# A change to a kernel

A Trainium2 kernel in raw Bass. Each change is traced through the code before it is run; then its result is given, and at the end why.

## The inputs

The reference program's inputs, by name, type and shape:

~~~text
L0_attn_x: float32 [4, 1024, 128]
L0_attn_w_down_q: float32 [64, 128]
L0_attn_w_down_kv: float32 [64, 128]
L0_attn_w_up_q: float32 [1024, 64]
L0_attn_w_up_k: float32 [1024, 64]
L0_attn_w_up_v: float32 [1024, 64]
L0_attn_w_out: float32 [128, 1024]
L0_attn_ln_scale: float32 [128]
L0_attn_ln_bias: float32 [128]
L0_ffn_router_kernel_DE: float32 [128, 8]
L0_ffn_kernel_gating_EDF: float32 [8, 128, 256]
L0_ffn_kernel_up_EDF: float32 [8, 128, 256]
L0_ffn_kernel_down_EFD: float32 [8, 256, 128]
~~~

## The kernel

This version passes the check below. Parts that the changes do not touch are left out, as marked.

~~~python
from contextlib import ExitStack
from itertools import count
import numpy as np
import concourse.bass as bass
from concourse import mybir
F32 = mybir.dt.float32
F32R = mybir.dt.float32r
F16 = mybir.dt.float16
BF16 = mybir.dt.bfloat16
U32 = mybir.dt.uint32
ALU = mybir.AluOpType
ACT = mybir.ActivationFunctionType
AX = mybir.AxisListType.X
P = 128
B, S, D = 4, 1024, 128
H, DH = 16, 64
E, F = 8, 256
LN_EPS = 1e-5
ROPE_BASE = 10000.0
SCALE = 1.0 / 8.0
TILES = S // P
HALF = 512
CHUNKS = S // HALF
PAIRS = H // 2
STEPS = 16
FT = F // P
VW = 130
VLO = VW - DH
WBLOCKS = 5
LAST = PAIRS * B - 1
EXPERT_UNITS = CHUNKS * E
TURNS = EXPERT_UNITS * FT
ROUTE_TURNS = (22, 24, 25, 26, 27, 28, 29, 30)
SPLIT_LAG = 2
DOWN_LAG = 4
HALF_TILES = HALF // P
ROUTE = 17
FEED = ([("proj", a, c, swap) for a in range(2) for c in range(CHUNKS) for swap in range(2)]
        + [("value", 0, c, 0) for c in range(CHUNKS)]
        + [("max", 0, t, c) for t in range(TILES) for c in range(CHUNKS)]
        + [("max", 1, 0, c) for c in range(CHUNKS)] + [("turn", 0, 0, 0)]
        + [("max", 1, t, c) for t in range(1, TILES) for c in range(CHUNKS)] + [("turn", 1, 0, 0)])
NFEED = len(FEED)
FEED_AT = {job: n for n, job in enumerate(FEED)}
ATTN = [("attn", 0, c, 0) for c in range(CHUNKS)]
OUT = [("out", 0, c, 0) for c in range(CHUNKS)]
FEED_IN = {0: FEED[0:3], 1: FEED[3:6], 2: FEED[6:8], 3: FEED[8:10], 4: FEED[10:12], 5: FEED[12:16], 6: FEED[16:18],
           7: FEED[18:22], 8: FEED[22:24], 9: FEED[24:27], 10: FEED[27:30], 11: FEED[30:33], 12: FEED[33:36],
           13: FEED[36:39], 14: FEED[39:43], 15: FEED[43:44]}
FINISH_IN = {6: ATTN, 8: OUT}
SCORE_BANKS, JOB_BANKS = 3, 3
KEY_TILES = 2 * STEPS
WEIGHTS_STEP, WOUT_STEP = 4, 12
POOL_STEPS = (4, 6, 7, 8, 10, 11, 12, 14)
DVE_STEPS = tuple(s for s in range(STEPS) if s not in POOL_STEPS)
LAG = 2
def jobs_in(step, feeds, finishes):
    return (FINISH_IN.get(step, []) if finishes else []) + (FEED_IN.get(step, []) if feeds else [])
IN_ORDER = [job for step in range(STEPS) for job in jobs_in(step, True, True)]
BANK_OF = {job: n % JOB_BANKS for n, job in enumerate(IN_ORDER)}
def low_parts_done(step):
    own = POOL_STEPS if step % STEPS in POOL_STEPS else DVE_STEPS
    return own is POOL_STEPS, len(own) * (step // STEPS) + own.index(step % STEPS) + 1
def program(nc, x, w_pairs, w_out, w_down, ln_scale, ln_bias, router, w_gate, w_up, w_dn,
            rope_cos, rope_sin, identity, expert_rows, expert_ids, out):
    with ExitStack() as ctx:
        def sb(name, shape, dt=F32, where=ctx):
            return where.enter_context(nc.sbuf_tensor(name, shape, dt))
        def sem(name):
            return ctx.enter_context(nc.semaphore(name))
        psum = ctx.enter_context(nc.psum_tensor("psum", [P, 8, HALF], F32))
        score_ps = [psum[:, i] for i in range(SCORE_BANKS)]
        bank = [psum[:, SCORE_BANKS + i] for i in range(JOB_BANKS)]
        outacc = psum[:, 6:8]
        latent_ps = [psum[:, 2 * i:2 * i + 2] for i in range(2)]
        turn_ps = psum[:, 4:6]
        gate_ps = [psum[:, i] for i in range(2)]
        up_ps = [psum[:, 2 + i] for i in range(2)]
        wrow_ps = psum[:, 4]
        down_ps = psum[:, 5]
        side_ps = [psum[:, 6 + i] for i in range(2)]
        def flat(t):
            return t.rearrange("p a n -> p (a n)")
        ident = sb("ident", [P, P])
        eps = sb("eps", [P, 1])
        spare = sb("spare", [P, 16])
        raw_two = sb("raw_two", [P, 2 * E * F])
        x_front = raw_two[:].rearrange("p (t d) -> p t d", d=D)
        oacc = sb("oacc", [D, B, S])
        moments_x = sb("moments_x", [P, B * TILES, 2])
        rstd_x = sb("rstd_x", [P, B * TILES])
        stats = sb("stats", [P, TILES, 6])
        moments = sb("moments", [P, TILES, 2])
        sdev = sb("sdev", [P, TILES])
        rstd = sb("rstd", [P, TILES])
        with ExitStack() as phase:
            def sb1(name, shape, dt=F32):
                return sb(name, shape, dt, phase)
            cos_sb = sb1("cos_sb", [P, S])
# ... lines 100 to 117 left out
            k_ones = [sb1(f"k_ones{h}", [DH + 2, S], F32R) for h in range(2)]
            row_max = [sb1(f"row_max{h}", [P, CHUNKS, TILES]) for h in range(2)]
            max_all = [sb1(f"max_all{h}", [P, TILES]) for h in range(2)]
            max_parts = [sb1(f"max_parts{h}", [P, 2 * TILES], F32R) for h in range(2)]
            max_turned = [sb1(f"max_turned{h}", [2 * TILES, P], F32R) for h in range(2)]
            probs = [sb1(f"probs{i}", [P, 2, HALF]) for i in range(4)]
# ... lines 124 to 199 left out
        wo_in, wo_hi_done, wo_done = sem("wo_in"), sem("wo_hi_done"), sem("wo_done")
        aux_ready, aux_taken = sem("aux_ready"), sem("aux_taken")
        out_ready, out_taken, aT_hi_done = sem("out_ready"), sem("out_taken"), sem("aT_hi_done")
        rope_sum, qk_hi_done, qk_lo_done = sem("rope_sum"), sem("qk_hi_done"), sem("qk_lo_done")
        both_in = [sem("both_in0"), sem("both_in1")]
        score_in = [sem("score_in0"), sem("score_in1")]
        max_whole = sem("max_whole")
        max_hi, max_split = sem("max_hi"), sem("max_split")
        rows_put = [sem("rows_put0"), sem("rows_put1")]
        scores_ready, probs_done = sem("scores_ready"), sem("probs_done")
        lo_dve, lo_pool = sem("lo_dve"), sem("lo_pool")
        pv_done, o_copied, o_recip, o_added, o_done = (
            sem("pv_done"), sem("o_copied"), sem("o_recip"), sem("o_added"), sem("o_done"))
# ... lines 213 to 234 left out
        def batch_of(t, b):
            return t[:, bass.ds(b * TILES, TILES), :]
        def in_dram(t, b):
            return t[bass.ds(b, 1)].rearrange("b (t p) d -> p (b t) d", p=P)
        @block.sync
        def _(sp):
# ... lines 241 to 244 left out
            def load_weights(pair):
                sp.dma_start(w_raw[:], w_pairs[bass.ds(pair, 1)].rearrange("a p c n -> p (a c) n")).then_inc(raw_in, 16)
                sp.dma_start(wo_raw[:], w_out[bass.ds(pair, 1)].rearrange("a p n -> (a p) n")).then_inc(wo_in, 16)
            load_weights(0)
            def put(dst, src, h, signal):
                sp.dma_start(dst.bitcast(F32), src[h * DH:(h + 1) * DH, :].bitcast(F32)).then_inc(signal, 16)
            def feed(n, par, first):
# ... lines 252 to 260 left out
                for h in range(2):
# ... lines 262 to 264 left out
                    put(k_ones[h][0:DH, :], rot[1], h, score_in[h])
                    sp.wait_ge(aux_taken, n * NFEED + (FEED_AT[("turn", h, 0, 0)] + 1))
                    for part in range(2):
                        sp.dma_start(q_max[h][DH + part:DH + part + 1, :].bitcast(F32),
# ... lines 269 to 294 left out
        def _(pe):
            def free(n, m, before):
                if before in ATTN:
                    pe.wait_ge(out_taken, 4 * m + (ATTN.index(before) + 1))
                elif before in OUT:
                    pe.wait_ge(out_taken, 4 * m + (OUT.index(before) + 3))
                elif before is not None:
                    pe.wait_ge(aux_taken, n * NFEED + (FEED_AT[before] + 1))
            def feed_job(n, b, bank, which):
                kind, a, t, c = which
                if kind == "proj":
                    for w in (w_hi, w_lo):
                        mm = pe.matmul(bank, w[:, 2 * a + c, :], c_both[a][b][:, t * HALF:(t + 1) * HALF],
                                       start=w is w_hi, stop=w is w_lo)
                elif kind == "value":
                    for i in range(HALF // P):
                        for w in (w_hi, w_lo):
                            k0 = t * HALF + i * P
                            mm = pe.matmul(bank[:, i * P:(i + 1) * P], c_both[1][b][:, k0:k0 + P], w[:, 4, :],
                                           start=w is w_hi, stop=w is w_lo)
                elif kind == "max":
                    if which == ("max", 0, 0, 0):
                        pe.wait_ge(qk_hi_done, 2 * n + 2)
                    rows = slice(a * DH, (a + 1) * DH)
                    mm = pe.matmul(bank, qk_hi[0][rows, t * P:(t + 1) * P], qk_hi[1][rows, c * HALF:(c + 1) * HALF],
                                   start=True, stop=True)
                else:
                    pe.wait_ge(max_split, 2 * n + (a + 1))
                    mm = pe.transpose(bank[0:2 * TILES, 0:P], max_parts[a][:].bitcast(F32), ident[:])
                mm.then_inc(aux_ready, 1)
            def turn_attention(m, bank, c):
                pe.wait_ge(o_done, m * 4 + (3 + c))
                for t in range(HALF // P):
                    mm = pe.transpose(bank[:, t * P:(t + 1) * P], attn[:, c * (HALF // P) + t, :], ident[:])
                mm.then_inc(out_ready, 1)
            def project_out(m, bank, c):
                pe.wait_ge(out_taken, 4 * m + (c + 1))
                for k, (w, a) in enumerate(((wo_hi, aT_hi), (wo_lo, aT_hi), (wo_hi, aT_lo))):
                    mm = pe.matmul(bank, w[:], a[:, c * HALF:(c + 1) * HALF], start=k == 0, stop=k == 2)
                mm.then_inc(out_ready, 1)
            def score(g, par, s, i, first):
                h, qh, kp = s // 8, s % 8 // 4, s % 4
                tile = 2 * s + i
                at = tile % SCORE_BANKS
                if tile >= SCORE_BANKS:
                    pe.wait_ge(probs_done, g * KEY_TILES + (tile - SCORE_BANKS + 1))
                elif not first:
                    pe.wait_ge(probs_done, g * KEY_TILES - ((KEY_TILES - 1 - at) % SCORE_BANKS))
                if i == 0 and s % 8 == 0:
                    pe.wait_ge(both_in[h], 64 * g + 64)
                    pe.wait_ge(score_in[h], 32 * g + 32)
                    pe.wait_ge(rows_put[h], 32 * g + 32)
                k0 = (2 * kp + i) * P
                pe.matmul(score_ps[at], k_twice[par][h][:, k0:k0 + P],
                          q_both[par][h][:, qh * HALF:(qh + 1) * HALF], start=True, stop=False)
                mm = pe.matmul(score_ps[at], k_ones[h][:, k0:k0 + P],
                               q_max[h][:, qh * HALF:(qh + 1) * HALF], start=False, stop=True)
                mm.then_inc(scores_ready, 1)
            def values(g, par, s, i, first):
                t = s % STEPS
                h, kp = t // 8, t % 4
                pool, count = low_parts_done(s)
                if i == 0:
                    if s == 0:
                        pe.wait_ge(aux_taken, g * NFEED + (FEED_AT[("value", 0, 1, 0)] + 1))
                    if kp == 0 and not (first and s == 0):
                        pe.wait_ge(o_copied, g * 4 + s // 4)
                    pe.wait_ge(lo_pool if pool else lo_dve, g * 8 + count)
                high = probs[t % 4][:, i, :].bitcast(BF16).rearrange("p (n two) -> p n two", two=2)
                v = vsl[par][:, 2 * kp + i, h, :]
                for q in range(4):
                    acc = outacc[:, q // 2, q % 2 * VW:(q % 2 + 1) * VW]
                    opens = kp == 0 and i == 0 and q % 2 == 0
                    pe.matmul(acc, high[:, q * P:(q + 1) * P, 1], v, start=opens, stop=False, skip_group_check=True)
                    mm = pe.matmul(acc[:, 0:VLO], probs_lo[t % 4][:, i, q * P:(q + 1) * P], v[:, 0:VLO],
                                   start=False, stop=kp == 3 and i == 1, skip_group_check=True)
                if i == 1:
                    mm.then_inc(pv_done, 1)
            def attend(g, b, pair, feeds, finishes):
                par = b % 2
                in_bank = {BANK_OF[job]: (g, job) for job in FEED}
                for s in range(STEPS):
                    jobs = jobs_in(s, feeds, finishes)
                    for k in range(4):
                        if k < 2:
                            score(g, par, s, k, not finishes)
                        elif s >= LAG or finishes:
                            values(g, par if s >= LAG else 1 - par, s - LAG, k - 2, not finishes)
                        if k < len(jobs):
                            which, at = jobs[k], BANK_OF[jobs[k]]
                            free(in_bank[at][0], g - 1, in_bank[at][1])
                            if which in ATTN:
                                turn_attention(g - 1, bank[at], which[2])
                            elif which in OUT:
                                if which == OUT[0] and b == 1:
                                    pe.wait_ge(wo_done, pair + 1)
                                project_out(g - 1, bank[at], which[2])
                            else:
                                if which == FEED[0] and b == B - 1:
                                    pe.wait_ge(w_done, pair + 2)
                                feed_job(g + 1, (b + 1) % B, bank[at], which)
                            in_bank[at] = (g + 1, which)
            pe.wait_ge(consts_in, 16 * len(first_consts))
            pe.wait_ge(fills_done, 1)
            for b in range(B):
                pe.wait_ge(n_ready, b + 1)
                if b:
                    pe.wait_ge(h_done, b)
                for t in range(TILES):
                    mm = pe.transpose(flat(turn_ps)[:, t * P:(t + 1) * P], n_front[:, t, :], ident[:])
                mm.then_inc(n_turned, 1)
                pe.wait_ge(h_done, b + 1)
                if b:
# ... lines 408 to 416 left out
            for which in FEED:
                at = BANK_OF[which]
                free(0, None, in_bank.get(at))
                feed_job(0, 0, bank[at], which)
                in_bank[at] = which
            attend(0, 0, 0, True, False)
            with pe.Fori(0, PAIRS - 1) as pair:
# ... lines 424 to 428 left out
            for s in range(STEPS, STEPS + LAG):
                for i in range(2):
                    values(LAST, (B - 1) % 2, s - LAG, i, False)
            free(None, LAST - 1, OUT[-1])
            for c in range(CHUNKS):
                turn_attention(LAST, bank[BANK_OF[ATTN[c]]], c)
            for c in range(CHUNKS):
                project_out(LAST, bank[BANK_OF[OUT[c]]], c)
            def turn_tokens(side, src, at, signal):
                for t in range(HALF_TILES):
                    mm = pe.transpose(side_ps[side][:, t * P:(t + 1) * P], src(at * HALF_TILES + t), ident[:])
                mm.then_inc(signal, 1)
            def channels(t):
                return o_now[:, t * P:(t + 1) * P]
            def normed(t):
                return z_sb[:, t, :]
            def expert_sums(t):
                return dT[:, t % HALF_TILES * P:(t % HALF_TILES + 1) * P]
            def router_logits(n):
                pe.wait_ge(z_copied, CHUNKS * n + CHUNKS)
                for t in range(TILES):
                    mm = pe.matmul(side_ps[0][:, t * E:(t + 1) * E], zT[:, t * P:(t + 1) * P], router_sb[:],
                                   start=True, stop=True)
                mm.then_inc(logits_ready, 1)
            def turn_routing(n):
                pe.wait_ge(route_dve, ROUTE * n + ROUTE)
                for c in range(CHUNKS):
                    for t in range(HALF_TILES):
                        mm = pe.transpose(side_ps[1 - c][0:2 * E, t * P:(t + 1) * P],
                                          w_both[:, c * HALF_TILES + t, :], ident[:])
                    mm.then_inc(w_turned, 1)
            def hidden(dst, w_hi, w_lo, e, ft, c):
                f0 = e * F + ft * P
                for k, (w, z) in enumerate(((w_hi, zT_hi), (w_lo, zT_hi), (w_hi, zT_lo))):
                    mm = pe.matmul(dst, w[:, f0:f0 + P], z[:, c * HALF:(c + 1) * HALF], start=k == 0, stop=k == 2)
                return mm
            def down(b, v, first=False):
                c, e, ft = v % TURNS // (E * FT), v % (E * FT) // FT, v % FT
                if e == 0 and ft == 0 and not (first and c == 0):
                    pe.wait_ge(dT_done, CHUNKS * b + c)
                pe.wait_ge(f_lo_done, TURNS * b + (v + 1))
                w0 = (e * FT + ft) * D
                for k, (w, f) in enumerate(((wn_hi, f_hi), (wn_lo, f_hi), (wn_hi, f_lo))):
                    mm = pe.matmul(down_ps, w[:, w0:w0 + D], f[v % 4][:],
                                   start=e == 0 and ft == 0 and k == 0, stop=e == E - 1 and ft == FT - 1 and k == 2)
                mm.then_inc(down_done, 1)
            def spread_weights(b, u, first):
                c, e = u // E, u % E
                if e == 0:
                    pe.wait_ge(wT_done, CHUNKS * b + (c + 1))
                if not first:
                    pe.wait_ge(wrow_done, EXPERT_UNITS * b + u)
                pe.matmul(wrow_ps, rows_r[:, e * P:(e + 1) * P], wT[:, c * HALF:(c + 1) * HALF],
                          start=True, stop=True).then_inc(wrow_ready, 1)
            def expert_turns(b, first, front):
                n = b + 1
                for v in range(TURNS):
# ... lines 486 to 505 left out
                    if v == 6 and not first:
                        pe.wait_ge(res_done, CHUNKS * n + 2) if front else pe.wait_ge(wT_done, CHUNKS * b + 2)
                        pe.wait_ge(dT_done, CHUNKS * b)
                        turn_tokens(0, expert_sums, 1, d_turned)
# ... lines 510 to 520 left out
                    if v == 24:
                        pe.wait_ge(z_copied, CHUNKS * n + 2) if front else pe.wait_ge(wT_done, CHUNKS * b + 1)
                        pe.wait_ge(dT_done, CHUNKS * b + 1)
                        turn_tokens(1, expert_sums, 0, d_turned)
# ... lines 525 to 533 left out
            turn_tokens(1, normed, 1, z_turned)
            pe.wait_ge(econsts_in, 16 * len(expert_consts))
            router_logits(0)
            turn_routing(0)
            pe.wait_ge(rows_done, 1)
            pe.wait_ge(stage_lo, len(experts))
            expert_turns(0, True, True)
            with pe.Fori(0, B - 2) as i:
# ... lines 542 to 548 left out
        def _(act):
            def split_weights(pair):
                act.wait_ge(raw_in, 16 * pair + 16)
                act.activation(w_hi[:], w_raw[:], ACT.Copy).then_inc(w_hi_done, 1)
            def split_output(pair):
                act.wait_ge(wo_in, 16 * pair + 16)
                act.activation(wo_hi[:], wo_raw[:], ACT.Copy).then_inc(wo_hi_done, 1)
            def sdev_of(k, variances):
                act.wait_ge(ln_moments, k)
                act.activation(sdev[:], variances, ACT.Sqrt, bias=eps[:]).then_inc(ln_sdev, 1)
            def split_rotated(n, a, first):
                act.wait_ge(rope_sum, n * 4 + (2 * a + 2))
                if not first:
                    act.wait_ge(score_in[1], 32 * n)
                act.activation(qk_hi[a][:], rot[a][:], ACT.Copy).then_inc(qk_hi_done, 1)
            def split_values(n, par, c):
                which = ("value", 0, c, 0)
                tiles = HALF // P
                act.wait_ge(aux_ready, n * NFEED + (FEED_AT[which] + 1))
                act.activation(vsl[par][:, c * tiles:(c + 1) * tiles, :, 0:DH],
                               bank[BANK_OF[which]].rearrange("p (t h d) -> p t h d", h=2, d=DH),
                               ACT.Copy).then_inc(v_hi_done, 1)
            def split_attention(m, c):
                act.wait_ge(out_ready, 4 * m + (c + 1))
                act.activation(aT_hi[:, c * HALF:(c + 1) * HALF], bank[BANK_OF[ATTN[c]]], ACT.Copy).then_inc(aT_hi_done, 1)
            def exponent(g, s, i):
                tile = 2 * s + i
                act.wait_ge(scores_ready, g * KEY_TILES + (tile + 1))
                act.activation(probs[s % 4][:, i, :], score_ps[tile % SCORE_BANKS], ACT.Exp,
                               scale=SCALE).then_inc(probs_done, 1)
            def copy_out(g, s):
                act.wait_ge(pv_done, g * STEPS + (s + 1))
                act.activation(o_sb[s // 4 % 2][:].rearrange("p a q n -> p a (q n)"), outacc[:, :, 0:2 * VW],
                               ACT.Copy).then_inc(o_copied, 1)
            def normalise(g, s):
                half = s // 4
                act.wait_ge(o_added, g * 4 + (half + 1))
                act.wait_ge(o_recip, g * 4 + (half + 1))
                t = s % STEPS
                h, qh = t // 8, t % 8 // 4
                for q in range(4):
                    last = act.activation(attn[:, qh * 4 + q, h * DH:(h + 1) * DH], o_sum[half % 2][:, q, :], ACT.Copy,
                                          scale=o_rden[half % 2][:, q:q + 1])
                last.then_inc(o_done, 1)
            def lagged(g, s, finishes):
                if s % 4 == 2 and (s >= 6 or finishes):
                    copy_out(g, s - 3)
                if s % 4 == 1 and (s >= 9 or finishes):
                    normalise(g, s - 6)
            def attend(g, b, pair, feeds, finishes, more=True):
                for s in range(STEPS):
                    lagged(g, s, finishes)
                    exponent(g, s, 0)
                    if finishes and s == 6:
                        split_attention(g - 1, 0)
                    if feeds and s == 3:
                        split_values(g + 1, 1 - b % 2, 0)
                    exponent(g, s, 1)
                    if finishes and s == 6:
                        split_attention(g - 1, 1)
                    if feeds and s == 3:
                        split_values(g + 1, 1 - b % 2, 1)
                    if feeds and s in (2, 3):
                        split_rotated(g + 1, s - 2, False)
                    if b == B - 2 and s == WEIGHTS_STEP and more:
                        act.wait_ge(aux_ready, (g + 1) * NFEED + (FEED_AT[("value", 0, 1, 0)] + 1))
                        split_weights(pair + 1)
                    if b == 0 and s == WOUT_STEP:
                        if finishes:
                            act.wait_ge(out_ready, 4 * g)
                        split_output(pair)
            act.wait_ge(fills_done, 1)
            split_weights(0)
            act.wait_ge(consts_in, 16 * len(first_consts))
            for b in range(B):
                if b:
# ... lines 625 to 652 left out
            def deviations(k, n):
                act.wait_ge(mv_done[k], n + 1)
                act.activation(ln_dev[k][:], ln_mv[k][:, :, 1], ACT.Sqrt, bias=eps[:]).then_inc(dev_done[k], 1)
            def copy_input(n, c):
                act.wait_ge(z_turned, CHUNKS * n + (c + 1))
                act.activation(zT[:, c * HALF:(c + 1) * HALF], side_ps[c], ACT.Copy).then_inc(z_copied, 1)
            def split_input(n, c):
                cols = slice(c * HALF, (c + 1) * HALF)
                act.wait_ge(z_copied, CHUNKS * n + 2)
                act.activation(zT_hi[:, cols], zT[:, cols], ACT.Copy).then_inc(z_hi_done, 1)
            def router_exp(n):
                act.wait_ge(route_dve, ROUTE * n + 2)
                act.activation(lexp[:], lg[:], ACT.Exp).then_inc(route_act, 1)
            def chosen_exp(n):
                act.wait_ge(route_dve, ROUTE * n + 7)
                act.activation(egap[:], gap[:], ACT.Exp).then_inc(route_act, 1)
            def copy_routing(n, c):
                act.wait_ge(w_turned, CHUNKS * n + (c + 1))
                act.activation(wT[:, c * HALF:(c + 1) * HALF], side_ps[1 - c][0:2 * E, :], ACT.Copy).then_inc(wT_done, 1)
            def copy_sums(count, chunks, alone=False):
                act.wait_ge(down_done, count)
                if not alone:
                    act.wait_ge(d_turned, chunks - 1)
                act.activation(dT[:], down_ps, ACT.Copy).then_inc(dT_done, 1)
            def normalise_output(n, quarter):
                if not quarter:
                    act.wait_ge(inv_done[2], 2 * n + 2)
                for k in range(TILES // 4):
                    t = quarter * (TILES // 4) + k
                    last = act.activation(nf_sb[:, t, :], moe_sb[:, t, :], ACT.Identity, scale=ln_inv[2][:, t:t + 1],
                                          bias=out_shift[:, t:t + 1])
                if quarter == 3:
                    last.then_inc(nf_done, 1)
            def high(b, v, first=False):
                act.wait_ge(fuse_done, TURNS * b + (v + 1))
                if not (first and v < 4):
                    act.wait_ge(down_done, TURNS * b + (v - 3))
                act.activation(f_hi[v % 4][:], fuse[v % 4][:], ACT.Copy).then_inc(f_hi_done, 1)
            def copy_weights(b, u):
                act.wait_ge(wrow_ready, EXPERT_UNITS * b + (u + 1))
                act.activation(wrow_sb[u % 2][:], wrow_ps, ACT.Copy).then_inc(wrow_done, 1)
# ... lines 694 to 761 left out
        def _(dve):
# ... lines 763 to 770 left out
            def split_weights(pair):
                dve.wait_ge(w_hi_done, pair + 1)
                dve.tensor_tensor(w_lo[:], w_raw[:], w_hi[:], ALU.subtract).then_inc(w_done, 1)
            def split_output(pair):
                dve.wait_ge(wo_hi_done, pair + 1)
                dve.tensor_tensor(wo_lo[:], wo_raw[:], wo_hi[:], ALU.subtract).then_inc(wo_done, 1)
            spares = count()
            def standing():
                at = next(spares) % 16
                dve.memset(spare[:, at:at + 1], 0.0)
            def moments_of(k, src, into, inverse):
                standing()
# ... lines 783 to 793 left out
            def normalise(src, dst, means, inverse, tiles=range(TILES)):
                for t in tiles:
                    last = dve.tensor_scalar(dst[:, t, :], src[:, t, :], means[:, t, 0:1], inverse[:, t:t + 1],
                                             ALU.subtract, ALU.mult)
                return last
            def norm_twice(b):
                tokens = batch_of(x_front, b)
                means = moments_x[:, b * TILES:(b + 1) * TILES, :]
                inverse = rstd_x[:, b * TILES:(b + 1) * TILES]
                dve.wait_ge(x_in, 16 * B)
                moments_of(b + 1, tokens, means, inverse)
                dve.tensor_tensor(var_y[:], means[:, :, 1], inverse, ALU.mult).then_inc(ln_steps, 1)
                dve.wait_ge(ln_steps, 2 * b + 1)
                dve.tensor_tensor(var_y[:], var_y[:], inverse, ALU.mult).then_inc(ln_steps, 1)
                dve.wait_ge(y_sdev, b + 1)
                dve.reciprocal(rstd_y[:], sdev_y[:]).then_inc(ln_y_inverse, 1)
                dve.wait_ge(ln_y_inverse, 2 * b + 1)
                dve.tensor_tensor(rstd_y[:], rstd_y[:], inverse, ALU.mult).then_inc(ln_y_inverse, 1)
                dve.wait_ge(ln_y_inverse, 2 * b + 2)
                if b:
                    dve.wait_ge(n_turned, b)
                normalise(tokens, n_front, means, rstd_y).then_inc(n_ready, 1)
            def feed_job(n, par, which, first):
                at = FEED_AT[which]
                kind, a, t, c = which
                src = bank[BANK_OF[which]]
                if kind != "value":
                    dve.wait_ge(aux_ready, n * NFEED + (at + 1))
                if kind == "proj":
                    k = 2 * a + t
                    cols = slice(t * HALF, (t + 1) * HALF)
                    if c == 0:
                        if k == 2 and not first:
                            dve.wait_ge(score_in[1], 32 * n)
                        dve.tensor_tensor(rot[a][:, cols], src, cos_sb[:, cols], ALU.mult).then_inc(aux_taken, 1)
                    else:
                        if k >= 2:
                            dve.wait_ge(rope_sum, n * 4 + (k - 1))
                        dve.tensor_tensor(t_sin[k % 2][:], src, sin_sb[:, cols], ALU.mult).then_inc(aux_taken, 1)
                elif kind == "value":
                    tiles = slice(t * (HALF // P), (t + 1) * (HALF // P))
                    dve.wait_ge(v_hi_done, CHUNKS * n + (t + 1))
                    dve.tensor_tensor(vsl[par][:, tiles, :, VLO:VW], src.rearrange("p (t h d) -> p t h d", h=2, d=DH),
                                      vsl[par][:, tiles, :, 0:DH], ALU.subtract).then_inc(aux_taken, 1)
                elif kind == "max":
                    dve.tensor_reduce(row_max[a][:, c, t:t + 1], src, AX, ALU.max).then_inc(aux_taken, 1)
                    if t == TILES - 1 and c == CHUNKS - 1:
                        dve.wait_ge(aux_taken, n * NFEED + (at + 1))
                        dve.tensor_tensor(max_all[a][:], row_max[a][:, 0, :], row_max[a][:, 1, :],
                                          ALU.max).then_inc(max_whole, 1)
                        dve.wait_ge(max_whole, 2 * n + (a + 1))
                        dve.tensor_scalar(max_parts[a][:, 0:TILES], max_all[a][:], -1.0, None, ALU.mult).then_inc(max_hi, 1)
                        dve.wait_ge(max_hi, 2 * n + (a + 1))
                        dve.scalar_tensor_tensor(out=max_parts[a][:, TILES:2 * TILES], in0=max_all[a][:], scalar=-1.0,
                                                 in1=max_parts[a][:, 0:TILES], op0=ALU.mult,
                                                 op1=ALU.subtract).then_inc(max_split, 1)
                else:
                    dve.tensor_copy(max_turned[a][:], src[0:2 * TILES, 0:P]).then_inc(aux_taken, 1)
            def split_attention(m, c):
                cols = slice(c * HALF, (c + 1) * HALF)
                dve.wait_ge(aT_hi_done, CHUNKS * m + (c + 1))
                dve.tensor_tensor(aT_lo[:, cols], bank[BANK_OF[ATTN[c]]], aT_hi[:, cols], ALU.subtract).then_inc(out_taken, 1)
            def add_projected(m, b, c):
                total = oacc[:, b, c * HALF:(c + 1) * HALF]
                dve.wait_ge(out_ready, 4 * m + (c + 3))
                dve.tensor_tensor(total, bank[BANK_OF[OUT[c]]], total, ALU.add).then_inc(out_taken, 1)
            def low(g, s):
                dve.wait_ge(probs_done, g * KEY_TILES + (2 * s + 2))
                p = probs[s % 4][:].rearrange("p a n -> p (a n)")
                dve.tensor_tensor(probs_lo[s % 4][:].rearrange("p a n -> p (a n)"), p,
                                  p.bitcast(BF16).rearrange("p (n two) -> p n two", two=2)[:, :, 1],
                                  ALU.subtract).then_inc(lo_dve, 1)
            def lagged(g, s, finishes):
                if (s >= 1 or finishes) and s <= STEPS and (s - 1) % STEPS in DVE_STEPS:
                    low(g, s - 1)
                if s % 4 == 3 and (s >= 7 or finishes):
                    half = (s - 4) // 4
                    dve.wait_ge(o_copied, g * 4 + (half + 1))
                    sums = o_sb[half % 2][:].rearrange("p a q n -> p (a q) n")[:, :, DH]
                    dve.reciprocal(o_rden[half % 2][:], sums).then_inc(o_recip, 1)
            def attend(g, b, pair, feeds, finishes, more=True):
                for s in range(STEPS):
                    lagged(g, s, finishes)
                    for which in jobs_in(s, feeds, finishes):
                        if which in ATTN:
                            split_attention(g - 1, which[2])
                        elif which in OUT:
                            add_projected(g - 1, (b - 1) % B, which[2])
                        else:
                            feed_job(g + 1, 1 - b % 2, which, False)
                    if b == B - 2 and s == WEIGHTS_STEP and more:
                        split_weights(pair + 1)
                    if b == 0 and s == WOUT_STEP:
                        split_output(pair)
            split_weights(0)
            dve.wait_ge(consts_in, 16 * len(first_consts))
            for b in range(B + 1):
                if b < B:
                    norm_twice(b)
                if b:
                    for i in range(2):
                        dve.wait_ge(c_hi_done, 2 * (b - 1) + (i + 1))
                        c = c_both[i][b - 1][DH:P, :]
                        dve.tensor_tensor(c, flat(latent_ps[i])[DH:P, :], c, ALU.subtract).then_inc(c_lo_done, 1)
            for which in FEED:
                feed_job(0, 0, which, True)
            attend(0, 0, 0, True, False)
            with dve.Fori(0, PAIRS - 1) as pair:
                for b in range(1, B):
                    attend(pair * B + b, b, pair, True, True)
                attend(pair * B + B, 0, pair + 1, True, True)
            for b in range(1, B):
                attend(LAST - (B - 1 - b), b, PAIRS - 1, b < B - 1, True, False)
            for s in (STEPS, STEPS + 3):
                lagged(LAST, s, True)
            for c in range(CHUNKS):
                split_attention(LAST, c)
            for c in range(CHUNKS):
                add_projected(LAST, B - 1, c)
            def move_projected(n):
                dve.tensor_copy(o_now[:], oacc[:, bass.ds(n, 1), :].rearrange("p a n -> p (a n)")).then_inc(o_moved, 1)
            def attention_residual(n, half):
                normalise(batch_of(x_all, n), y_sb, batch_of(moments_x, n), rstd_x[:, bass.ds(n * TILES, TILES)],
                          half_of(half)).then_inc(y_done, 1)
            def add_residual(n, c):
                tiles = slice(c * HALF_TILES, (c + 1) * HALF_TILES)
                dve.wait_ge(y_done, CHUNKS * n + (c + 1))
                dve.wait_ge(o_turned, CHUNKS * n + (c + 1))
                dve.tensor_tensor(res_sb[:, tiles, :], side_ps[1 - c].rearrange("p (t d) -> p t d", d=D), y_sb[:, tiles, :],
                                  ALU.add).then_inc(res_done, 1)
            def statistics(k, n, src, half):
                if k == 2 or k == 0 and not half:
                    standing()
                for t in range(half * HALF_TILES, (half + 1) * HALF_TILES):
                    last = dve.bn_stats(ln_st[k][:, t, :], src[:, t, :])
                if half:
                    last.then_inc(st_done[k], 1)
            def means_of(k, n):
                dve.wait_ge(st_done[k], n + 1)
                standing()
                for t in range(TILES):
                    last = dve.bn_aggr(ln_mv[k][:, t, :], ln_st[k][:, t, :])
                last.then_inc(mv_done[k], 1)
            def inverses(k, n):
                dve.wait_ge(dev_done[k], n + 1)
                dve.reciprocal(ln_inv[k][:], ln_dev[k][:]).then_inc(inv_done[k], 1)
            def output_shift(n):
                dve.wait_ge(inv_done[2], 2 * n + 1)
                dve.scalar_tensor_tensor(out=out_shift[:], in0=ln_mv[2][:, :, 0], scalar=-1.0, in1=ln_inv[2][:],
                                         op0=ALU.mult, op1=ALU.mult).then_inc(inv_done[2], 1)
            def half_of(half):
                return range(half * HALF_TILES, (half + 1) * HALF_TILES)
            def normalise_attention(n, half):
                if not half:
                    dve.wait_ge(inv_done[0], n + 1)
                normalise(res_sb, n1_sb, ln_mv[0], ln_inv[0], half_of(half)).then_inc(n1_done, 1)
            def add_tokens(n):
                x1 = batch_of(x_all, n)
                dve.wait_ge(n1_done, 2 * n + 2)
                dve.tensor_tensor(x1, x1, n1_sb[:], ALU.add).then_inc(x1_done, 1)
                dve.wait_ge(x1_done, n + 1)
            def normalise_input(n, half):
                if not half:
                    dve.wait_ge(inv_done[1], n + 1)
                normalise(batch_of(x_all, n), z_sb, ln_mv[1], ln_inv[1], half_of(half)).then_inc(z_done, 1)
            def low_input(n, c):
                cols = slice(c * HALF, (c + 1) * HALF)
                dve.wait_ge(z_hi_done, CHUNKS * n + (c + 1))
                dve.tensor_tensor(zT_lo[:, cols], zT[:, cols], zT_hi[:, cols], ALU.subtract).then_inc(z_lo_done, 1)
            def over(t):
                return t.unsqueeze(2).to_broadcast([P, TILES, E])
            def route(n, part):
                def step(ins, k):
                    ins.then_inc(route_dve, 1)
                    dve.wait_ge(route_dve, ROUTE * n + k)
                if part == 0:
                    dve.wait_ge(logits_ready, n + 1)
                    logits = side_ps[0][:, 0:TILES * E].rearrange("p (t e) -> p t e", e=E)
                    step(dve.tensor_reduce(lmax[:], logits, AX, ALU.max), 1)
                    step(dve.tensor_tensor(lg[:], logits, over(lmax[:]), ALU.subtract), 2)
                elif part == 1:
                    dve.wait_ge(route_act, 2 * n + 1)
                    step(dve.tensor_reduce(lsum[:], lexp[:], AX, ALU.add), 3)
                    step(dve.reciprocal(lrec[:], lsum[:]), 4)
                elif part == 2:
                    step(dve.tensor_tensor(pr[:], lexp[:], over(lrec[:]), ALU.mult), 5)
                    standing()
                    for t in range(TILES):
                        last = dve.max(top[:, t, :], pr[:, t, :])
                    step(last, 6)
                elif part == 3:
                    step(dve.tensor_tensor(gap[:], top[:, :, 1], top[:, :, 0], ALU.subtract), 7)
                    standing()
                    for t in range(TILES):
                        last = dve.max_index(top_at[:, t, :], top[:, t, :], pr[:, t, :])
                    step(last, 8)
                elif part == 4:
                    step(dve.tensor_copy(top_f[:], top_at[:]), 9)
                    dve.tensor_tensor(hot_1[:], ids_sb[:], over(top_f[:, :, 0]), ALU.is_equal)
                    step(dve.tensor_tensor(hot_2[:], ids_sb[:], over(top_f[:, :, 1]), ALU.is_equal), 10)
                elif part == 5:
                    dve.wait_ge(route_act, 2 * n + 2)
                    step(dve.tensor_scalar(eden[:], egap[:], 1.0, None, ALU.add), 11)
                    step(dve.reciprocal(w_1[:], eden[:]), 12)
                elif part == 6:
                    step(dve.tensor_tensor(w_2[:], egap[:], w_1[:], ALU.mult), 13)
                    dve.tensor_tensor(hot_w1[:], hot_1[:], over(w_1[:]), ALU.mult)
                    step(dve.tensor_tensor(hot_w2[:], hot_2[:], over(w_2[:]), ALU.mult), 14)
                else:
                    step(dve.tensor_tensor(wfull[:], hot_w1[:], hot_w2[:], ALU.add), 15)
                    step(dve.tensor_copy(w_high[:], wfull[:]), 16)
                    dve.tensor_copy(w_both[:, :, 0:E], w_high[:].bitcast(F32))
                    step(dve.tensor_tensor(w_both[:, :, E:2 * E], wfull[:], w_high[:].bitcast(F32), ALU.subtract), ROUTE)
            def low_hidden(b, v):
                dve.wait_ge(f_hi_done, TURNS * b + (v + 1))
                dve.tensor_tensor(f_lo[v % 4][:], fuse[v % 4][:], f_hi[v % 4][:], ALU.subtract).then_inc(f_lo_done, 1)
            def take_sums(c, side, chunks):
                dve.wait_ge(d_turned, chunks)
                dve.tensor_copy(moe_sb[:, c * HALF_TILES:(c + 1) * HALF_TILES, :].rearrange("p t d -> p (t d)"),
                                side_ps[side]).then_inc(d_taken, 1)
            def expert_turns(b, first, front):
                n = b + 1
                for v in range(TURNS):
                    dve.wait_ge(up_ready, TURNS * b + (v + 1))
                    dve.wait_ge(actw_done, TURNS * b + (v + 1))
                    if not first or v >= 4:
                        dve.wait_ge(f_lo_done, TURNS * b + (v - 3))
                    dve.tensor_tensor(fuse[v % 4][:], up_ps[v % 2], actw_sb[v % 2][:], ALU.mult).then_inc(fuse_done, 1)
                    if not first or v >= SPLIT_LAG:
                        low_hidden(b, v - SPLIT_LAG)
                    if front:
# ... lines 1025 to 1053 left out
                        if v in ROUTE_TURNS:
                            route(n, ROUTE_TURNS.index(v))
                    if v == 2:
                        low_input(b, 1)
# ... lines 1058 to 1094 left out
            for half in range(CHUNKS):
                normalise_input(0, half)
            dve.wait_ge(econsts_in, 16 * len(expert_consts))
            dve.tensor_copy(rows_r[:], rows_in[:]).then_inc(rows_done, 1)
            low_input(0, 0)
            for part in range(len(ROUTE_TURNS)):
                route(0, part)
            dve.wait_ge(x_rest, 16 * (B - 1))
# ... lines 1103 to 1114 left out
        @block.gpsimd
        def _(pool):
            def rope_add(n, at):
                a, t = at // 2, at % 2
                pool.wait_ge(aux_taken, n * NFEED + (FEED_AT[("proj", a, t, 1)] + 1))
                part = rot[a][:, t * HALF:(t + 1) * HALF]
                pool.tensor_tensor(part, part, t_sin[at % 2][:], ALU.add).then_inc(rope_sum, 1)
            def low_rotated(n, a):
                pool.wait_ge(qk_hi_done, 2 * n + (a + 1))
                pool.tensor_tensor(rot[a][:], rot[a][:], qk_hi[a][:].bitcast(F32), ALU.subtract).then_inc(qk_lo_done, 1)
            def low(g, s):
                pool.wait_ge(probs_done, g * KEY_TILES + (2 * s + 2))
                p = probs[s % 4][:].rearrange("p a n -> p (a n)")
                pool.tensor_tensor(probs_lo[s % 4][:].rearrange("p a n -> p (a n)"), p,
                                   p.bitcast(BF16).rearrange("p (n two) -> p n two", two=2)[:, :, 1],
                                   ALU.subtract).then_inc(lo_pool, 1)
            def add_parts(g, s):
                half = (s - 4) // 4
                pool.wait_ge(o_copied, g * 4 + (half + 1))
                sums = o_sb[half % 2][:].rearrange("p a q n -> p (a q) n")
                pool.tensor_tensor(o_sum[half % 2][:], sums[:, :, 0:DH], sums[:, :, VLO:VW], ALU.add).then_inc(o_added, 1)
            def attend(g, feeds, finishes):
                for s in range(STEPS):
                    if s % 4 == 3 and (s >= 7 or finishes):
                        add_parts(g, s)
                    if s - 1 in POOL_STEPS:
                        low(g, s - 1)
                    for at in {0: (0,), 1: (1, 2), 2: (3,)}.get(s, ()) if feeds else ():
                        rope_add(g + 1, at)
                    if feeds and s in (3, 4):
                        low_rotated(g + 1, s - 3)
            for at in range(4):
# ... lines 1147 to 1156 left out
            for k, (_, hi, lo) in enumerate(experts):
                pool.wait_ge(stage_hi, k + 1)
                pool.tensor_tensor(lo[:], stage[k], hi[:].bitcast(F32), ALU.subtract).then_inc(stage_lo, 1)
            def add_output(n):
                x1 = batch_of(x_all, n)
                pool.tensor_tensor(x1, x1, nf_sb[:], ALU.add).then_inc(result_done, 1)
            def expert_turns(b, first):
                for v in range(TURNS):
                    if v == 22 and not first:
                        pool.wait_ge(nf_done, b)
                    pool.wait_ge(act_done, TURNS * b + (v + 1))
                    pool.wait_ge(wrow_done, EXPERT_UNITS * b + (v // FT + 1))
                    if not first or v >= 2:
                        pool.wait_ge(fuse_done, TURNS * b + (v - 1))
                    pool.tensor_tensor(actw_sb[v % 2][:], act_sb[v % 2][:], wrow_sb[v // FT % 2][:],
                                       ALU.mult).then_inc(actw_done, 1)
                    if v == 22 and not first:
                        add_output(b - 1)
# ... lines 1175 to 1177 left out
            expert_turns(B - 1, False)
            pool.wait_ge(nf_done, B)
            add_output(B - 1)
def rope_tables():
    inv_freq = 1.0 / ROPE_BASE ** (np.arange(0, DH, 2, dtype=np.float32) / DH)
    angles = np.outer(np.arange(S, dtype=np.float32), inv_freq)
    cos = np.concatenate([np.cos(angles), np.cos(angles)], -1)[:, ::2]
    sin = np.concatenate([np.sin(angles), np.sin(angles)], -1)[:, ::2]
    cos = np.repeat(cos, 2, axis=1)
    sin = np.stack([-sin, sin], axis=-1).reshape(S, DH)
    return (np.ascontiguousarray(np.tile(cos, (1, 2)).T.astype(np.float32)),
            np.ascontiguousarray(np.tile(sin, (1, 2)).T.astype(np.float32)))
def kernel(**inputs):
# ... lines 1191 to 1194 left out
    def rows_twice(w):
        return np.concatenate([w.T, w.T], axis=0)
    def swapped(w):
        return w.reshape(H * DH // 2, 2, DH)[:, ::-1].reshape(H * DH, DH)
# ... lines 1199 to 1220 left out
    for name, value in arrays.items():
        fed[f"{name}_dram"] = np.ascontiguousarray(value)
        args[name] = nc.dram_tensor(f"{name}_dram", value.shape, _mybir.dt.from_np(value.dtype), kind="ExternalInput").ap()
    out = nc.dram_tensor("out_dram", (B, S, D), _mybir.dt.float32, kind="ExternalOutput").ap()
# ... lines 1225 to 1228 left out
~~~

## The check

Each version is built for the chip and then run in the instruction-level simulator with its race detector on. The run must end, and the outputs must be finite and agree with the reference within bounds. A version can fail by a data race, a semaphore race, a deadlock, NaN or inf, wrong values, a read of memory that it has not written, or a refusal by the build. The simulator fills memory that was never written with NaN and refuses most reads of bytes that still belong to an earlier tile. The race detector takes semaphore waits and drains, with what follows from them, as order. Queue order serves between TensorE's matmuls and transposes, except in the row-tile case below; on another engine it does not order a compute instruction's write after an earlier compute instruction's read, whatever the distance. It also counts as data races, when nothing orders them, two engines on one PSUM bank and 32-partition quadrant, reads included; two matmuls from different row tiles of one tiling mode into one bank and quadrant; and two Pool instructions in which different Q7 cores both read or both write the same 16 partitions, the cores being counted from each operand's start partition. A wait on an engine's compute instruction covers its earlier compute instructions. Most reads of SBUF or PSUM bytes last written under another tensor's name are refused, padding included.

## Change 1, to the kernel above

~~~diff
--- before.py
+++ after.py
@@ -51,7 +51,7 @@
 SCORE_BANKS, JOB_BANKS = 3, 3
 KEY_TILES = 2 * STEPS
 WEIGHTS_STEP, WOUT_STEP = 4, 12
-POOL_STEPS = (4, 6, 7, 8, 10, 11, 12, 14)
+POOL_STEPS = (4, 5, 7, 8, 9, 11, 12, 13, 15)
 DVE_STEPS = tuple(s for s in range(STEPS) if s not in POOL_STEPS)
 LAG = 2
 def jobs_in(step, feeds, finishes):
@@ -359,7 +359,7 @@
                         pe.wait_ge(aux_taken, g * NFEED + (FEED_AT[("value", 0, 1, 0)] + 1))
                     if kp == 0 and not (first and s == 0):
                         pe.wait_ge(o_copied, g * 4 + s // 4)
-                    pe.wait_ge(lo_pool if pool else lo_dve, g * 8 + count)
+                    pe.wait_ge(lo_pool if pool else lo_dve, g * len(POOL_STEPS if pool else DVE_STEPS) + count)
                 high = probs[t % 4][:, i, :].bitcast(BF16).rearrange("p (n two) -> p n two", two=2)
                 v = vsl[par][:, 2 * kp + i, h, :]
                 for q in range(4):
~~~

### Trace

1. Hunks.
 - Hunk 1: `POOL_STEPS` goes from 8 steps to 9, (4, 5, 7, 8, 9, 11, 12, 13, 15). `DVE_STEPS` becomes (0, 1, 2, 3, 6, 10, 14), which is 7 steps. It touches who writes `probs_lo[s % 4]` and the counts of `lo_pool` and `lo_dve`.
 - Hunk 2: the wait in `values` scales its base by the length of the owning tuple instead of 8. It touches the same two semaphores.

2. Base of the count. `low_parts_done(s)` returns `len(own) * (step // STEPS) + own.index(step % STEPS) + 1`. With g = 0 and s = 4 the result is Pool, 0 + 1, so PE waits for `lo_pool` >= 1. Step 13 has index 7, so the wait is 8. Step 14 is DVE index 6, so the wait is `lo_dve` >= 7. For s = -2 at g = 1: -2 // 16 = -1, so 7 * (-1) + 7 = 0, plus g * 7 gives 7. Both formulas agree, provided that each batch makes 9 Pool increments and 7 DVE increments.

3. Does DVE make 7 per batch? Its `lagged` runs `low(g, s - 1)` when `(s - 1) % STEPS in DVE_STEPS`. In g = 0 it fires at s = 1, 2, 3, 4, 7, 11 and 15, for steps 0, 1, 2, 3, 6, 10 and 14. That makes 7, all inside the batch. At s = 0 with finishes, (-1) % 16 = 15 is no longer in `DVE_STEPS`, so nothing fires. The DVE count is right, and step 15 has left DVE.

4. Does Pool make 9 per batch? Pool's `attend` has `for s in range(STEPS)` and `if s - 1 in POOL_STEPS: low(g, s - 1)`. Here s - 1 runs from -1 to 14, with no modulo. It fires at s = 5, 6, 8, 9, 10, 12, 13 and 14, for steps 4, 5, 7, 8, 9, 11, 12 and 13: 8 increments. Step 15 would need s = 16, which the range excludes, and at s = 0 of the next batch -1 is not 15. So the printed loop never computes the low part of step 15 on either engine.

5. Could batch 0 stop earlier? PE in `attend(0, ...)` reaches values of step 13 at s = 15. It asks for `lo_pool` >= 8, which Pool supplies at its s = 14 after `probs_done` >= 28. That needs scores through step 13, issued by PE two steps before. Batch 0 gets through.

6. Is there a race over `probs_lo` on the way? Step 4 (Pool) rewrites slot 0, written by DVE at step 0. PE reads slot 0 in values(0) at s = 2 after the `lo_dve` wait, and issues the step 4 scores later. `exponent` waits `scores_ready`, and Pool's `low` waits `probs_done` >= 10. The chain orders both the earlier write and the reads. Step 6 on DVE reuses slot 2 after step 2 with the same chain. The neighbouring Pool lows of steps 4 and 5 use slots 0 and 1, disjoint, with full partition ranges on every operand. No race shows here.

7. Batch 1, from PE's side. At s = 0, values(1, -2) waits `lo_dve` >= 7, which is met. At s = 1, k = 2, values(1, -1) runs: -1 % 16 = 15 is Pool with index 8, so count = 9 * (-1) + 9 = 0, and the wait is `lo_pool` >= 9. Pool has made 8.

8. Can the ninth increment come from batch 1's own work? Pool's next `low` is step 4 of g = 1, waiting `probs_done` >= 32 + 10 = 42. PE has issued scores for steps 0 and 1 only, tiles 0 to 3, so `probs_done` can reach at most 36. The scores of steps 2 to 4 stand behind PE's blocked wait in PE's own stream. ACT at s = 2 also stops in `copy_out(1, -1)` on `pv_done` >= 16, while PE has finished steps 0 to 14, making 15. The cycle is PE on `lo_pool`, Pool on `probs_done`, ACT on `pv_done`.

9. Left-out lines of the Pool block hold its calls of `attend`. The diff does not alter them, and before it step 15 belonged to DVE, so a Pool low of step 15 there would have no role; the verdict rests on the printed loop.

10. Weighing. The stale-data effect of a missing `probs_lo` for step 15 would come after the wait, so it is not reached. The stall in batch 1 depends on counts alone and holds on every schedule, and no earlier race was found. The forecast is that the run hangs at the first carried-over step 15.

Verdict before the run: it deadlocks (chance of passing: 2 in 100).

### Result

The version deadlocked.

~~~text
DeadlockException: Deadlock detected!
simulate(): machine quiescent with 23 timeline(s) still parked — deadlock:
  core 0 I-1100: parked on SemWait { wait: SyncWait { sync_type: semaphore, id: 145, ant_name: Some("lo_pool"), wait_mode: sem_ge_reg, wait_value: None, wait_reg: Some("PE_tmp_1097") }, receive_overhead_ns: 29 }
  core 0 I-12446: parked on SemWait { wait: SyncWait { sync_type: semaphore, id: 126, ant_name: Some("aux_taken"), wait_mode: sem_ge_reg, wait_value: None, wait_reg: Some("Pool_tmp_12443") }, receive_overhead_ns: 35 }
  core 0 I-13441: parked on SemWait { wait: SyncWait { sync_type: semaphore, id: 125, ant_name: Some("aux_ready"), wait_mode: sem_ge_reg, wait_value: None, wait_reg: Some("DVE_tmp_9689") }, receive_overhead_ns: 11 }
[cut]
~~~

## Trying a fix

Steps 4 and 7 found this: PE's `lo_pool` line is the wait for 9. The Pool and DVE lines, on `aux_taken` and `aux_ready`, fit the feed job behind PE's blocked `values`. The rest is cut. Pool must do step 15 once per batch; ending `attend` with it also covers `LAST`.

~~~diff
--- before.py
+++ after.py
@@ -1144,4 +1144,6 @@
                     if feeds and s in (3, 4):
                         low_rotated(g + 1, s - 3)
+                if STEPS - 1 in POOL_STEPS:
+                    low(g, STEPS - 1)
             for at in range(4):
                 rope_add(0, at)
~~~

Each batch now gives nine `lo_pool` increments. The added wait, `probs_done` >= 32g + 32, needs only scores and exponents of the same batch, and PE's `values` before them reach step 12 at most, so no cycle forms. Slot 3 is reused only after PE's wait. The remaining risk is a left-out order that leaned on DVE's old low of step 15; the printed chains show none, so a pass is likely. Chance of passing: 88 in 100.

The patched version passed the check.

The run confirms that the ninth `lo_pool` increment per batch ends the deadlock with all 9 steps kept on Pool; it was not run on a chip. The fault is cured. Pool's next `rope_add` now stands behind the low part of step 15. That `attend` runs once per batch, `LAST` included, rests on left-out calls and was a guess there; the pass supports it.

## Why change 1 failed

The deciding rule comes from the code: a `wait_ge` passes only if the increments exist. Before the change Pool's last step was 14, reached at s = 15. Step 15 belonged to DVE, whose modulo test picks it up at s = 0 of the next batch and whose `lagged(LAST, s, True)` at s = 16 serves the last one. A chip would hang too, since the missing instruction is in no queue; that is not run. The Trainium skill's hang guide names an unsatisfiable semaphore wait as a usual cause.

The trace in hindsight. The forecast was right. Step 4 decided it with 8 Pool increments, and step 7 gave the unmet wait for 9; both recount correctly.

Step 8 is false in "Pool on `probs_done`". The message shows Pool parked on `aux_taken`. PE issues feed jobs `FEED[0]` to `FEED[4]` of batch 2 and blocks before `FEED[5]`, so `rope_add(2, 2)` at s = 1 waits for 2 * 44 + 6 = 94, before any `low` of batch 1. The 42 against 36 for `probs_done` is correct arithmetic but is not where Pool stands. The step also omits DVE, parked on `aux_ready`.

Step 9 names left-out Pool lines and does not rest on them. The deadlock shows that nothing there supplies the ninth increment in time, and the patched version passes with them unchanged.

To carry over. When steps move between engines' schedule tuples, run each engine's own loop for the last step, checking whether a lagged test such as `s - 1` wraps into the next batch, and compare the increments made with the count waited for.
